# A change to a kernel

A Trainium2 kernel in raw Bass. Each change is traced through the code before it is run; then its result is given, and at the end why.

## The inputs

From the reference program:

~~~python
kernel_name = 'mk_xattn_seq_d1_seqx_r8_e6c2ed'
_drawn_inputs = setup_inputs
def setup_inputs(seed: int=0):
    np.random.seed(seed)
    _w = jnp.asarray
    def _rec_inputs():
        import jax
        import jax.numpy as jnp
        _rk = jax.random.key(seed)
        x = -0.0002928 + 1 * jax.random.normal(jax.random.fold_in(_rk, 1), (16, 100, 128), jnp.float32)
        _lenS = 100 - jax.random.randint(jax.random.fold_in(_rk, 7), (16,), 0, max(1, 100 // 4) + 1, jnp.int32)
        _lenS2 = 1444 - jax.random.randint(jax.random.fold_in(_rk, 8), (16,), 0, max(1, 1444 // 4) + 1, jnp.int32)
        _ctx_1024P = jax.random.normal(jax.random.fold_in(_rk, 11), (16, 16, 128), jnp.float32)
        _ctx_1024c = jax.random.dirichlet(jax.random.fold_in(_rk, 511), 0.3 * jnp.ones((16,), jnp.float32), (16, 1444))
        _ctx_1024t = jnp.einsum('bsk,bkd->bsd', _ctx_1024c, _ctx_1024P)
        _ctx_1024t = _ctx_1024t * jax.lax.rsqrt(jnp.mean(jnp.square(_ctx_1024t)) + 1e-12) * 0.953939
        ctx_1024 = -1.39393e-06 + 0.999914 * (_ctx_1024t + 0.3 * jax.random.normal(jax.random.fold_in(_rk, 611), (16, 1444, 128), jnp.float32))
        return (x, ctx_1024)
    x, ctx_1024 = _rec_inputs()
    def _L0_xattn_setup():
        import jax, jax.numpy as jnp
        import numpy as np
        B, L, D_E = (2, 256, 128)
        H, D_Q = (16, 64)
        EPS = 1e-05
        key = jax.random.key(seed)
        ks = jax.random.split(key, 12)
        s_in = 1.0 / np.sqrt(D_E)
        s_mid = 1.0 / np.sqrt(H * D_Q)
        return {'pre_q': jax.random.normal(ks[0], (B, L, D_E), jnp.float32), 'pre_k': jax.random.normal(ks[1], (B, L, D_E), jnp.float32), 'Wq': jax.random.normal(ks[2], (D_E, H * D_Q), jnp.float32) * s_in, 'bq': jnp.zeros((H * D_Q,), jnp.float32), 'Wk': jax.random.normal(ks[3], (D_E, H * D_Q), jnp.float32) * s_in, 'bk': jnp.zeros((H * D_Q,), jnp.float32), 'Wv': jax.random.normal(ks[4], (D_E, H * D_Q), jnp.float32) * s_in, 'bv': jnp.zeros((H * D_Q,), jnp.float32), 'Wo': jax.random.normal(ks[5], (H * D_Q, D_E), jnp.float32) * s_mid, 'bo': jnp.zeros((D_E,), jnp.float32), 'gamma': jnp.ones((D_E,), jnp.float32), 'beta': jnp.zeros((D_E,), jnp.float32)}
    _L0_xattn_all = _L0_xattn_setup()
    _L0_xattn_in = {k: v for k, v in _L0_xattn_all.items() if k in ('Wq', 'bq', 'Wk', 'bk', 'Wv', 'bv', 'Wo', 'bo', 'gamma', 'beta')}
    del _L0_xattn_all
    return {'x': x, 'ctx_1024': ctx_1024, 'L0_xattn_Wq': _L0_xattn_in['Wq'], 'L0_xattn_bq': _L0_xattn_in['bq'], 'L0_xattn_Wk': _L0_xattn_in['Wk'], 'L0_xattn_bk': _L0_xattn_in['bk'], 'L0_xattn_Wv': _L0_xattn_in['Wv'], 'L0_xattn_bv': _L0_xattn_in['bv'], 'L0_xattn_Wo': _L0_xattn_in['Wo'], 'L0_xattn_bo': _L0_xattn_in['bo'], 'L0_xattn_gamma': _L0_xattn_in['gamma'], 'L0_xattn_beta': _L0_xattn_in['beta']}
def setup_inputs(seed=0):
    import zlib
    import numpy as np
    out = dict(_drawn_inputs(seed))
    spreads = {'L0_xattn_bq': (0.0, 0.417),
     'L0_xattn_bk': (0.0, 0.8),
     'L0_xattn_bv': (0.0, 0.1),
     'L0_xattn_bo': (0.0, 0.1),
     'L0_xattn_gamma': (1.0, 0.2),
     'L0_xattn_beta': (0.0, 0.1)}
    factors = {}
    for name, (base, spread) in spreads.items():
        noise = np.random.default_rng([zlib.crc32(name.encode()), seed]).standard_normal(out[name].shape)
        drawn = base * np.exp(spread * noise) if base else spread * noise
        out[name] = jnp.asarray(drawn.astype(out[name].dtype))
    for name, factor in factors.items():
        out[name] = (out[name] * factor).astype(out[name].dtype)
    return out
~~~

## The kernel

This version passes the check below. Parts that the changes do not touch are left out, as marked.

~~~python
from contextlib import ExitStack
import concourse.bass as bass
from concourse import mybir
ALU = mybir.AluOpType
ACT = mybir.ActivationFunctionType
AX = mybir.AxisListType
F32 = mybir.dt.float32
F16 = mybir.dt.float16
P = 128
HEAD_DIM = 64
EPS = 1e-5
C_RANGE = 2.0 ** 5
C_SUM_RANGE = 2.0 ** 12
AX_RANGE = 2.0 ** 14
O_PART = 2.0 ** -5
# ... lines 16 to 18 left out
def cross_attention_kernel(nc, x, ctx_in, Wq, bq, Wk, bk, Wv, bv, Wo, bo, gamma, beta, out):
    B, QL, D = x.shape
# ... lines 21 to 24 left out
    ROWS = H * QL
    KT = -(-KL // P)
    KTAIL = KL - (KT - 1) * P
    assert 3 * KTAIL <= P and B % 2 == 0
    WHOLE, HALF = divmod(ROWS, P)
    assert HALF == P // 2 and WHOLE % 2 == 0
    IN_PAIR = 2 * WHOLE + 1
# ... lines 32 to 34 left out
    N = IN_PAIR * (B // 2)
# ... lines 36 to 39 left out
    FIRST_PARTS = 2
# ... lines 41 to 44 left out
    TG = 4
    NT = KT // TG
    HG = 4
    NG = H // HG
    XG = 4
    NX = B // XG
    RING = 8
    P32S = 2
    UNSCALES = 4
    SCALE = float(HEAD_DIM) ** -0.5
    G_AT = 1
    G_AT_FIRST = 4
    LOAD_AT = 1
    STORE_AT = 2
    CHI_AT = (4, 6, 7)
    FIN_AT = 6
    SUM_AT = (5, 8)
    TOTAL_AT = 9
    SUMS = 2
    CT_HI_AT = 7
# ... lines 65 to 70 stand in the diff
        return IN_PAIR * (b // 2) + MIXED * (b % 2)
    def last_tile(b):
        return first_tile(b) + WHOLE
    def segments(n):
        pair, i = divmod(n, IN_PAIR)
        if i < MIXED:
            return ((2 * pair, P * i, P, 0),)
        if i == MIXED:
            return ((2 * pair, P * WHOLE, HALF, 0), (2 * pair + 1, 0, HALF, HALF))
        return ((2 * pair + 1, HALF + P * (i - MIXED - 1), P, 0),)
    def unit(n):
        pair, i = divmod(n, IN_PAIR)
        u, place = divmod(i, 2) if i < MIXED else (MIXED // 2, 0) if i == MIXED else divmod(i + 1, 2)
        return UNITS * pair + u, place
    def tiles_of(u):
# ... lines 86 to 88 left out
    def results_of(u):
# ... lines 90 to 92 left out
        b, row, rows, at = segments(tiles[0])[0]
# ... lines 94 to 97 left out
    def window(n):
        pair, i = divmod(n, IN_PAIR)
        return (2 * pair, i) if i < MIXED else (2 * pair + 1, i - MIXED)
    def halves(n):
        return 16 * (n // 2 + 1)
    def results_taken(b, rows):
        for u in range(unit(first_tile(b))[0], unit(last_tile(b))[0] + 1):
            for i, (owner, row, count, at) in enumerate(results_of(u)):
                if owner == b and row + count >= rows:
                    return results_before(u) + i + 1
    def in_parts(b):
        return FIRST_PARTS <= b < B - 1
    def turns(n):
        return 16 * (n // LOS + 1)
    with ExitStack() as es:
        def sb(name, shape, dt=F32):
            return es.enter_context(nc.sbuf_tensor(name, shape, dt))
        def sem(name):
            return es.enter_context(nc.semaphore(name))
# ... lines 117 to 121 left out
        c_hi = sb("c_hi", [P, 2, KT, D], F16)
        c_lo = sb("c_lo", [P, 2, KT, D], F16)
        ct_hi = sb("ct_hi", [P, 2, KT * P], F16)
        ct_lo = sb("ct_lo", [P, 2, KT * P], F16)
        c_raw = sb("c_raw", [P, 2, KT, D])
        ident = sb("ident", [P, P])
        ident_part = sb("ident_part", [P, 2, P])
# ... lines 129 to 133 left out
        x16 = early_sb[:, 2:4].rearrange("p i c e -> p (i c e)").bitcast(F16)[:, 0:2 * B * QL].rearrange(
            "p (b i q) -> p b i q", i=2, q=QL)
        late_sb = sb("late_sb", [P, PAIRS, P])
        wo_sb = late_sb
        z, zn, zg, y = [late_sb[0:QL, 2 * i:2 * i + 2, :] for i in range(4)]
        bv_sb = sb("bv_sb", [P, PAIRS])
        ax_parts = sb("ax_parts", [P, 2, NG])
        ax_max = sb("ax_max", [P, 2])
        ax_top = sb("ax_top", [P, 2])
# ... lines 143 to 148 left out
        x_sb = sb("x_sb", [QL, B, D])
        xT = sb("xT", [P, B, QL])
        a_sb = sb("a_sb", [P, H, P])
        m_sb = sb("m_sb", [P, H, P])
        m16 = a_sb[:, :, :].rearrange("p h e -> p (h e)").bitcast(F16).rearrange("p (h i e) -> p h i e", i=2, e=P)
        o16 = xT[:, :, :].rearrange("p b q -> p (b q)").bitcast(F16).rearrange("p (i r) -> p i r", i=2)
        m_parts = sb("m_parts", [P, 2])
        m_max = sb("m_max", [P, 1])
        m_top = sb("m_top", [P, 1])
        m_un = sb("m_un", [P, 1])
        m_scale = sb("m_scale", [P, 1])
        fin_un = sb("fin_un", [P, 2])
# ... lines 161 to 164 left out
        c_tail = sb("c_tail", [P, 2, D], F16)
        unused = sb("unused", [P, KT // SUMS * D + 256], mybir.dt.bfloat16)
        c_max = sb("c_max", [P, NT + 2])
        c_scaled = sb("c_scaled", [P, TG * D])
        alpha = sb("alpha", [P, 2])
        unscale = sb("unscale", [P, UNSCALES])
        g_raw = sb("g_raw", [P, H, QL])
        g_hi = sb("g_hi", [P, 2, ROWS], F16)
        g_lo = sb("g_lo", [P, 2, ROWS], F16)
        p32 = sb("p32", [P, P32S, SCOREW])
        bq_pairs = sb("bq_pairs", [P, PAIRS, 2])
        nmax = sb("nmax", [P, RING])
        psums = sb("psums", [P, RING])
        rsum = sb("rsum", [P, RING])
        rinv = sb("rinv", [P, RING])
# ... lines 180 to 185 stand in the diff
        rstd = sb("rstd", [QL, 2])
        mhalf = sb("mhalf", [QL, 1])
        ps = es.enter_context(nc.psum_tensor("ps", [P, 8, 512], F32))
        O_BANK, JOB_BANK = 6, 7
        s_w = [[sem(f"w_loaded{i}_{half}") for half in range(2)] for i in range(3)]
        s_small = sem("small_loaded")
        s_wo = sem("wo_loaded")
        s_x = [sem(f"x_loaded{i}") for i in range(2)]
        s_c = [sem(f"context_loaded{i}") for i in range(2)]
        s_bq = sem("bq_loaded")
        s_bvl = sem("bv_loaded")
        s_top = sem("context_max_spread")
        s_axt = sem("ax_max_spread")
        s_part_id = sem("identity_over_range_ready")
# ... lines 200 to 212 left out
        s_xres = sem("residual_ready")
        s_mc = sem("m_partition_max")
        s_mt = sem("m_max_spread")
        s_ma = sem("m_max")
# ... lines 217 to 223 left out
        s_fu = sem("output_unscale_ready")
# ... lines 225 to 228 left out
        s_axa = sem("ax_max")
# ... lines 230 to 236 left out
        s_us = sem("unscale_ready")
# ... lines 238 to 247 left out
        s_gv = sem("queries_copied")
        s_part = sem("queries_hi_ready")
        s_gs = sem("queries_split")
        s_sc = sem("scores_ready")
        s_nm = sem("neg_max_ready")
        s_exp = sem("exp_ready")
        s_rs = sem("row_sum_ready")
        s_ri = sem("row_inverse_ready")
        s_hi = sem("p_hi_ready")
        s_pt = sem("p_hi_tail_ready")
        s_lo = sem("p_lo_ready")
        s_th = [sem(f"p_hi_transposed{i}") for i in range(2)]
        s_tl = [sem(f"p_lo_transposed{i}") for i in range(LOS)]
# ... lines 261 to 266 stand in the diff
        s_vp = sem("var_plus_eps_ready")
        s_rd = sem("rstd_ready")
        s_zn = sem("normed_ready")
        s_zg = sem("gamma_applied")
        s_y = sem("y_ready")
        s_out = [sem(f"stored{i}") for i in range(2)]
        J_A, J_X, J_B = 4, 6, 7
        J_G = J_B + 2
        J_V0, J_V1, J_M0, J_M1, J_M2, J_M3, J_X1, J_X2, J_X3, J_R = range(J_G + NG, J_G + NG + 10)
        N_PRO = J_R + 1
        J_M = (J_M0, J_M1, J_M2, J_M3)
        A_JOBS = (J_A, J_A + 1, J_B, J_B + 1)
        BANKS = {J_X: 0, J_B: O_BANK, J_B + 1: JOB_BANK, J_G: 1, J_G + 1: 2, J_G + 2: 3, J_G + 3: 4,
# ... lines 280 to 291 left out
        MTOP_AT = IN_PAIR + TOP_AT
        M16_AT = MTOP_AT + 1
        RESIDUALS = 2
        WARM_UP = 12
        SUM_ORDER = [("context", 1, 0), ("context", 1, 1), ("a", 0, 0), ("a", 0, 1)]
        for n in range(N):
            w, r = window(n)
            if r in SUM_AT and w + 2 < B:
                SUM_ORDER.append(("context", w + 2, SUM_AT.index(r)))
            for name, at in (("x", X_SUM_AT), ("m", M_SUM_AT)):
                if n in at:
                    SUM_ORDER.append((name, 0, at.index(n)))
        def summed(name, b, i):
            return SUM_ORDER.index((name, b, i)) + 1
        def job_bank(k):
            return ps[:, BANKS.get(k, k if k < J_X else JOB_BANK), :]
# ... lines 308 to 317 left out
        def split(bank, n, w):
            return bank[:, 0:n * w].rearrange("p (n w) -> p n w", w=w)
        block = es.enter_context(nc.Block())
        @block.sync
        def _(sp):
            def load_context(b, g):
# ... lines 324 to 327 left out
                if g == NT - 1:
# ... lines 329 to 335 left out
            for g in range(NT):
                load_context(0, g)
            sp.dma_start(x_sb[:, 0:XG, :], x[0:XG, :, :].rearrange("b q d -> q b d")).then_inc(s_x[0], 16)
# ... lines 339 to 341 left out
            for g in range(NT):
                load_context(1, g)
            sp.dma_start(x_sb[:, XG:B, :], x[XG:B, :, :].rearrange("b q d -> q b d")).then_inc(s_x[1], 16)
            def transpose_context_hi(b):
                par = b % 2
                sp.wait_ge(s_chi, NT * (b + 1))
# ... lines 348 to 351 left out
            def transpose_context_lo(b):
                par = b % 2
                if b == 0:
                    sp.wait_ge(s_clf, NT)
                else:
                    sp.wait_ge(s_cl, NT * b)
# ... lines 358 to 381 left out
            for n in range(N + 1):
# ... lines 383 to 387 left out
                w, r = window(n)
                if LOAD_AT <= r < LOAD_AT + NT and w + 2 < B:
# ... lines 390 to 392 left out
                if r == CT_HI_AT and w + 1 < B:
                    transpose_context_hi(w + 1)
                if r == (CT_LO_AT if w else CT_LO_AT_FIRST) and w + 1 < B:
# ... lines 396 to 398 left out
            store(B - 2)
            store(B - 1)
            for par in range(2):
                sp.wait_ge(s_out[par], 16 * (B // 2))
        @block.tensor
        def _(pe):
# ... lines 405 to 409 left out
                elif k == J_X1:
                    pe.wait_ge(s_gv, NG)
                elif k == J_R:
                    pe.wait_ge(s_gv, 2 * NG)
                return job_bank(k)
            def half_rows(h):
                return slice(HEAD_DIM * (h % 2), HEAD_DIM * (h % 2) + HEAD_DIM)
            def project_queries(bank, b, g):
                for c in range(HG):
                    mm = pe.matmul(bank[:, c * QL:(c + 1) * QL], a_sb[:, HG * g + c, :], xT[:, b, :],
                                   start=True, stop=True)
                return mm
            def project_out_16(bank, heads):
# ... lines 423 to 429 stand in the diff
                for c in range(HG):
                    for a_part, x_part in ((0, 0), (1, 0), (0, 1)):
                        mm = pe.matmul(bank[:, c * QL:(c + 1) * QL], a16[:, HG * g + c, a_part, :], x16[:, b, x_part, :],
                                       start=(a_part + x_part == 0), stop=(x_part == 1))
                return mm
            def project_out(bank, par, heads):
                for h in heads:
                    mm = pe.matmul(bank[0:QL, 0:P], o_t[:, par, h * QL:(h + 1) * QL], m_sb[:, h, :],
                                   start=(h == 0), stop=(h == H - 1), skip_group_check=True)
                return mm
            def transpose_weights(i, half, k):
                bank = take(k)
                pe.wait_ge(s_w[i][half], 16)
                for c in range(4):
                    col = (4 * half + c) * P
                    mm = pe.transpose(bank[:, c * P:(c + 1) * P], w_raw[i][:, col:col + P], ident[:, :])
                mm.then_inc(s_fill, 1)
            def transpose_x(g, k):
                bank = take(k)
                pe.wait_ge(s_x[0 if g == 0 else 1], 16)
                for c in range(XG):
                    mm = pe.transpose(bank[:, c * QL:(c + 1) * QL], x_sb[:, XG * g + c, :], ident[0:QL, 0:QL])
                return mm
# ... lines 453 to 462 left out
            def head_products(lhs, rhs, g, k):
                bank = take(k)
                for c, h in enumerate(range(H)[every_other(g)]):
                    mm = pe.matmul(bank[:, c * P:(c + 1) * P], lhs[half_rows(h), h // 2, :],
                                   rhs[half_rows(h), h // 2, :], start=True, stop=True)
                mm.then_inc(s_fill, 1)
            def query_bias(bank):
                pe.wait_ge(s_bq, 32)
                for c in range(PAIRS):
                    mm = pe.matmul(bank[:, XG * QL + 2 * c:XG * QL + 2 * c + 2], w_t[1][:, c, :], bq_pairs[:, c, :],
                                   start=True, stop=True)
                return mm
            def spread(column):
                return column.to_broadcast([P, P])
# ... lines 477 to 487 stand in the diff
                pe.transpose(ps[:, JOB_BANK, 0:P], ident[:, :], ident[:, :])
            for half in range(2):
                for i in range(2):
                    transpose_weights(i, half, 2 * half + i)
            for k in range(4):
                emptied(pe, k)
            head_products_by_two(w_t[0], w_t[1], 0, J_A)
            query_bias(take(J_X))
            transpose_x(0, J_X).then_inc(s_fill, 1)
            spread_context_max(job_bank(J_G + 2), 0)
            head_products_by_two(w_t[0], w_t[1], 2, J_B)
            for k in (J_A, J_A + 1, J_X):
                emptied(pe, k)
            for g in range(NG):
                if g == 2:
                    emptied(pe, J_B)
                    emptied(pe, J_B + 1)
                    pe.wait_ge(s_us, 1)
# ... lines 506 to 528 left out
            def scores(n):
                bank = 3 * (n % 2)
                for b, row, rows, at in segments(n):
                    if n == first_tile(b):
                        pe.wait_ge(s_cth[b % 2], 16 * (b // 2 + 1))
                    g = (row + rows - 1) // (HG * QL)
                    if b == 0 and g == 0:
                        pe.wait_ge(s_gf, 1)
                    elif row == 0 or g > (row - 1) // (HG * QL):
# ... lines 538 to 542 left out
                for part in range(3):
                    for k in range(3):
                        a, e = KEYW * k, min(KEYW * k + KEYW, KL)
                        for b, row, rows, at in segments(n):
                            if part == 2 and k == 0 and n == first_tile(b):
                                pe.wait_ge(s_ctl[b % 2], 16 * (b // 2 + 1))
                            g = (g_hi, g_lo, g_hi)[part][:, b % 2, row:row + rows]
                            ct = (ct_hi, ct_hi, ct_lo)[part][:, b % 2, a:e]
                            mm = pe.matmul(ps[at:at + rows, bank + k, 0:e - a], g, ct, start=(part == 0), stop=(part == 2))
                mm.then_inc(s_sc, 1)
            def weigh_hi(u, tiles, first):
# ... lines 554 to 557 left out
                for b, row, rows, at in results_of(u):
                    if first and tiles_of(u)[0] == first_tile(b):
                        pe.wait_ge(s_chl, b + 1)
                    weigh_part(u, b, rows, at, [(c, pt_hi, t) for t in tiles for c in (c_hi, c_lo)], first, False)
            def weigh_lo(u):
                for n in tiles_of(u):
                    pe.wait_ge(s_tl[n % LOS], turns(n))
                for b, row, rows, at in results_of(u):
                    weigh_part(u, b, rows, at, [(c_hi, pt_lo, t) for t in range(KT - 1)] + [(c_tail, pt_lo, KT - 1)],
                               False, True).then_inc(s_pv, 1)
            def weigh_mixed(u):
                n, = tiles_of(u)
                pe.wait_ge(s_ot, results_before(u))
                for b, row, rows, at in results_of(u):
# ... lines 572 to 574 left out
                    weigh_part(u, b, rows, at, [(c, pt_hi, t) for t in range(KT - 1) for c in (c_hi, c_lo)], True, False)
                    pe.wait_ge(s_tl[n % LOS], turns(n))
                    weigh_part(u, b, rows, at, [(c_hi, pt_lo, t) for t in range(KT - 1)] + [(c_tail, pt_lo, KT - 1)],
                               False, True).then_inc(s_pv, 1)
            def weigh_part(u, b, rows, at, products, first, last):
                out_t = ps[:, O_BANK, at:at + rows]
                for i, (c, pt, t) in enumerate(products):
                    weights = c_tail[:, b % 2, :] if c is c_tail else c[:, b % 2, t, :]
                    moving = pt[:, u % PTS, 0, t, at:at + rows] if rows < P else pt[:, u % PTS, :, t, :]
                    mm = pe.matmul(out_t if rows < P else split(out_t, 2, P), weights, moving, start=(first and i == 0),
                                   stop=(last and i == len(products) - 1))
                return mm
# ... lines 587 to 598 left out
            def job(n):
                w, r = window(n)
                bank = ps[:, JOB_BANK, :]
                for k in ONCE.get(n, ()):
                    once(k)
                if n == FIRST_TOP:
                    emptied(pe, J_M1)
                    spread_context_max(bank, 1)
                b, g = w + 1, r - (G_AT if w else G_AT_FIRST)
                if 0 <= g < NG and b < B:
                    if g > 0:
                        pe.wait_ge(s_gv, NG * (b - 1) + g)
                    elif b == 2:
# ... lines 612 to 617 stand in the diff
                        if b == 3 and g == 0:
                            pe.wait_ge(s_16, NG + NX)
                        project_queries_16(bank, b, g).then_inc(s_gj, 1)
                g = r - FIN_AT
                if 0 <= g < NG and w > 0:
                    if g == 0:
                        if w == 1:
                            emptied(pe, J_R)
                            for k in J_M:
                                emptied(pe, k)
                        if b < B:
                            pe.wait_ge(s_gv, NG * b)
                        else:
                            pe.wait_ge(s_z, B - 2)
                        if in_parts(w - 1):
                            pe.wait_ge(s_ml, NG)
                        else:
                            pe.wait_ge(s_ot, RESULTS * w)
                    if in_parts(w - 1):
                        pe.wait_ge(s_os, NG * (w - 1 - FIRST_PARTS) + g + 1)
                        mm = project_out_16(bank, range(HG * g, HG * (g + 1)))
                    else:
# ... lines 640 to 653 stand in the diff
                    spread_ax_max(bank)
            def heads_in(u):
                return sum(rows for v in range(u) for b, row, rows, at in results_of(v) if b == B - 1) // QL
            def project_last(done, u):
                pe.wait_ge(s_ot, results_before(u))
                project_out(ps[:, JOB_BANK, :], (B - 1) % 2, range(done, heads_in(u)))
                return heads_in(u)
            for n in range(N + 2):
                if n < N:
                    if n == 0:
                        for k in (J_X, J_G, J_G + 1):
                            emptied(pe, k)
                    if n == 1:
# ... lines 667 to 675 left out
            pe.wait_ge(s_z, B - 1)
# ... lines 677 to 680 left out
            pe.wait_ge(s_ot, 2 * RESULTS * (B // 2))
            project_out(ps[:, JOB_BANK, :], (B - 1) % 2, range(done, H)).then_inc(s_fin, 1)
        def empty_prologue(eng, k, s_done, copy, scaled):
            eng.wait_ge(s_fill, k + 1)
            bank = job_bank(k)
            if k < J_A:
                last = copy(w_t[k % 2][:, 4 * (k // 2):4 * (k // 2) + 4, :], split(bank, 4, P))
            elif k in A_JOBS:
                last = scaled(a_sb[:, every_other(A_JOBS.index(k)), :], split(bank, HG, P), SCALE)
            elif k == J_X:
                last = copy(xT[:, 0:XG, :], split(bank, XG, QL))
            elif k in (J_V0, J_V1):
                half = 0 if k == J_V0 else 4
                last = copy(w_t[2][:, half:half + 4, :], split(bank, 4, P))
            elif k == J_R:
                last = copy(rows_b[:, :, :], split(bank, 3, P))
            elif k in J_M:
                last = scaled(m_sb[:, every_other(J_M.index(k)), :], split(bank, HG, P), 1.0 / P_RANGE)
            else:
                g = 1 + (J_X1, J_X2, J_X3).index(k)
                last = copy(xT[:, XG * g:XG * g + XG, :], split(bank, XG, QL))
            last.then_inc(s_done, 1)
        def finish_rows(eng, b):
            par = b % 2
            eng.wait_ge(s_rd, b + 1)
            eng.tensor_scalar(zn[:, par, :], z[:, par, :], mv[:, par, 0:1], rstd[:, par:par + 1], ALU.subtract,
                              ALU.mult).then_inc(s_zn, 1)
            eng.wait_ge(s_zn, b + 1)
            eng.tensor_tensor(zg[:, par, :], zn[:, par, :], rows_b[0:QL, 1, :], ALU.mult).then_inc(s_zg, 1)
# ... lines 710 to 712 left out
            eng.tensor_tensor(y[:, par, :], zg[:, par, :], rows_b[0:QL, 2, :], ALU.add).then_inc(s_y, 1)
        def query_columns(g):
            return slice(HG * QL * g, HG * QL * (g + 1))
# ... lines 716 to 718 left out
        def _(dve):
            scaled = lambda o, i, by: dve.tensor_scalar(o, i, by, None, ALU.mult)
# ... lines 721 to 724 left out
            dve.memset(c_max[:, NT:NT + 1], C_LEAST).then_inc(s_cleast, 1)
# ... lines 726 to 728 left out
            def context_max(g):
                if g == 0:
                    dve.wait_ge(s_c[0], context_landed(0))
                dve.tensor_reduce(c_max[:, g:g + 1], c_raw[:, 0, TG * g:TG * g + TG, :].rearrange("p t d -> p (t d)"),
                                  AX.X, ALU.max, apply_absolute_value=True).then_inc(s_am, 1)
                if g == NT - 1:
                    dve.wait_ge(s_cleast, 1)
                    dve.wait_ge(s_am, NT)
                    dve.tensor_reduce(c_max[:, NT + 1:NT + 2], c_max[:, 0:NT + 1], AX.X, ALU.max).then_inc(s_cm, 1)
            def context_total(b):
                dve.wait_ge(s_sum, summed("context", b, SUMS - 1))
                dve.wait_ge(s_top, b)
                dve.tensor_reduce(c_max[:, NT + 1:NT + 2], c_max[:, NT - SUMS:NT + 1], AX.X, ALU.add).then_inc(s_cm, 1)
            def context_scale(b, bank):
                dve.wait_ge(s_top, b + 1)
                if b > 1:
                    dve.wait_ge(s_chl, b - 1)
                if b >= UNSCALES:
# ... lines 747 to 753 stand in the diff
                heads = slice(HG * g, HG * g + HG)
                by = unscale[:, b % UNSCALES:b % UNSCALES + 1] if b < 3 else g_un_b[:, b % 2:b % 2 + 1]
                return dve.scalar_tensor_tensor(
                    out=g_raw[:, heads, :], in0=split(bank, HG, QL), scalar=by,
                    in1=gb_b[:, b % 2, heads].unsqueeze(2).to_broadcast([P, HG, QL]), op0=ALU.mult, op1=ALU.add)
            empty(0)
            empty(2)
            empty(J_A)
            for g in range(NT):
                context_max(g)
            context_scale(0, job_bank(J_G + 2))
            for g in range(NT):
                tiles = slice(TG * g, TG * g + TG)
                dve.wait_ge(s_chi, g + 1)
                dve.scalar_tensor_tensor(out=c_lo[:, 0, tiles, :].rearrange("p t d -> p (t d)"),
                                         in0=c_raw[:, 0, tiles, :].rearrange("p t d -> p (t d)"), scalar=alpha[:, 0:1],
                                         in1=c_hi[:, 0, tiles, :].rearrange("p t d -> p (t d)"),
                                         op0=ALU.mult, op1=ALU.subtract).then_inc(s_clf, 1)
            dve.wait_ge(s_gsc, 1)
            for g in range(NG):
                dve.wait_ge(s_fill, J_G + g + 1)
                copy_queries(0, g, job_bank(J_G + g)).then_inc(s_evd, 1)
                if g == 1:
                    dve.memset(ps[:, 2, LASTW:KEYW], NEVER).then_inc(s_never, 1)
                    dve.wait_ge(s_part, 1)
                    dve.tensor_tensor(g_lo[:, 0, query_columns(0)], query_group(0), g_hi[:, 0, query_columns(0)],
                                      ALU.subtract).then_inc(s_gf, 1)
            emptied(dve, J_A + 1)
# ... lines 782 to 788 stand in the diff
                dve.tensor_tensor(g_un[:, :], ax_un[:, 0:1], ax_un[:, 1:2], ALU.mult).then_inc(s_axs, 1)
# ... lines 790 to 796 stand in the diff
                dve.reciprocal(m_scale[:, :], m_un[:, :]).then_inc(s_ms, 1)
            def row_max(n):
                bank = 3 * (n % 2)
                dve.wait_ge(s_sc, n + 1)
                dve.tensor_reduce(nmax[:, n % RING:n % RING + 1], ps[:, bank:bank + 3, 0:KEYW], AX.XY, ALU.max,
                                  negate=True).then_inc(s_nm, 1)
            def row_inverse(n):
                i = n % RING
                dve.wait_ge(s_exp, n + 1)
                dve.tensor_scalar(rsum[:, i:i + 1], psums[:, i:i + 1], 1.0 / P_RANGE, None, ALU.mult).then_inc(s_rs, 1)
                dve.wait_ge(s_rs, n + 1)
                dve.reciprocal(rinv[:, i:i + 1], rsum[:, i:i + 1]).then_inc(s_ri, 1)
            def lo_part(n):
                par, i = n % 2, n % RING
                dve.wait_ge(s_hi, n + 1)
                if n >= LOS:
                    dve.wait_ge(s_tl[n % LOS], turns(n - LOS))
                dve.scalar_tensor_tensor(out=p_lo[:, n % LOS, 0:KL], in0=p32[:, n % P32S, 0:KL], scalar=rinv[:, i:i + 1],
                                         in1=p_hi[:, par, 0:KL], op0=ALU.mult, op1=ALU.subtract).then_inc(s_lo, 1)
            def take_queries(b, g):
                dve.wait_ge(s_gj, NG * (b - 1) + g + 1)
                dve.wait_ge(s_gsc, b + 1)
                dve.wait_ge(s_gs, NG * (b - 1) + g)
# ... lines 820 to 835 stand in the diff
                dve.bn_aggr(mv[:, par, :], stats[:, par, :]).then_inc(s_ag, 1)
            for n in range(N + 1):
                if n < N:
                    row_max(n)
                if n < LAG:
                    for k in ONCE.get(n, ()):
                        if k in BY_VECTOR:
                            empty(k)
                if n == FIRST_TOP - 2:
                    context_total(1)
                if n >= 1:
                    lo_part(n - 1)
                if n == N:
                    break
                w, r = window(n)
                if r == TOTAL_AT and w + 2 < B:
                    context_total(w + 2)
                if n == AX_TOTAL_AT:
                    dve.wait_ge(s_sum, summed("x", 0, 1))
                    dve.tensor_reduce(ax_max[:, :], ax_parts[:, :, :], AX.X, ALU.add).then_inc(s_axc, 1)
                if n == M_TOTAL_AT:
# ... lines 857 to 863 stand in the diff
                        if k in BY_VECTOR:
                            empty(k)
                if n == FIRST_TOP:
                    context_scale(1, ps[:, JOB_BANK, :])
                g = r - (G_AT if w else G_AT_FIRST)
                if 0 <= g < NG and w + 1 < B:
                    take_queries(w + 1, g)
                if r == (TOP_AT if w else TOP_AT_FIRST) and w + 2 < B:
                    context_scale(w + 2, ps[:, JOB_BANK, :])
                if n == AX_AT:
                    parts_scale()
                if n == MTOP_AT:
                    m_parts_scale()
            take_rows(B - 1)
            finish_rows(dve, B - 1)
        @block.scalar
        def _(act):
            for half in range(2):
                cols = slice(half * D_H // 2, (half + 1) * D_H // 2)
                act.dma_start(w_raw[1][:, cols], Wk[:, cols]).then_inc(s_w[1][half], 16)
            act.wait_ge(s_bqz, 1)
            for i in range(2):
                rows = slice(HEAD_DIM * i, HEAD_DIM * i + HEAD_DIM)
                act.dma_start(bq_pairs[rows, :, i:i + 1], bq.rearrange("(c i p o) -> i p c o", i=2, p=HEAD_DIM, o=1)[i],
                              allow_slow_non_contiguous=True).then_inc(s_bq, 16)
            act.wait_ge(s_ident, 1)
            act.activation(table[:, :], ident[:, 0:1], ACT.Exp)
# ... lines 891 to 893 left out
            def context_hi(b, g):
# ... lines 895 to 899 left out
                act.activation(c_hi[:, b % 2, tiles, :], c_raw[:, b % 2, tiles, :], ACT.Copy,
                               scale=alpha[:, b % 2:b % 2 + 1]).then_inc(s_chi, 1)
            for k in (1, 3, J_A + 1, J_X):
                empty(k)
            act.activation(gb_sb[:, :], job_bank(J_X)[:, XG * QL:XG * QL + H], ACT.Copy, scale=SCALE).then_inc(s_gb, 1)
            for g in range(NT):
# ... lines 906 to 911 left out
            def magnitudes(place, rows, data, total):
                if place > 1:
                    act.wait_ge(s_sum, place - 1)
                act.activation(unused[0:rows, 0:data.shape[1]], data, ACT.Abs, accum_out=total).then_inc(s_sum, 1)
            def context_sum(b, i):
# ... lines 917 to 920 left out
                magnitudes(summed("context", b, i), P, c_raw[:, b % 2, tiles, :].rearrange("p t d -> p (t d)"),
                           c_max[:, NT - SUMS + i:NT - SUMS + i + 1])
# ... lines 923 to 928 left out
            def x_sum(i):
                act.wait_ge(s_x[1], 16)
                act.wait_ge(s_axz, 1)
                magnitudes(summed("x", 0, i), QL, x_sb[:, B // 2 * i:B // 2 * (i + 1), :].rearrange("p b d -> p (b d)"),
                           ax_parts[0:QL, 1, i:i + 1])
# ... lines 934 to 938 left out
            def exponentials(n):
# ... lines 940 to 944 left out
                act.activation(p32[:, n % P32S, :].rearrange("p (k w) -> p k w", w=KEYW), ps[:, bank:bank + 3, 0:KEYW],
                               ACT.Exp, bias=nmax[:, i:i + 1], accum_out=psums[:, i:i + 1]).then_inc(s_exp, 1)
            def hi_part(n):
                par, i = n % 2, n % RING
                act.wait_ge(s_ri, n + 1)
                if n > 1:
                    act.wait_ge(s_th[par], halves(n - 2))
                act.activation(p_hi[:, par, 0:KL], p32[:, n % P32S, 0:KL], ACT.Copy, scale=rinv[:, i:i + 1]).then_inc(s_hi, 1)
            def hi_tail(n):
                par, i = n % 2, n % RING
                if n >= LOS:
                    act.wait_ge(s_tl[n % LOS], turns(n - LOS))
# ... lines 957 to 962 stand in the diff
                    if row == 0 and b > 1:
                        act.wait_ge(s_fin, b - 1)
                    act.activation(o_t[:, b % 2, row:row + rows], ps[:, O_BANK, at:at + rows], ACT.Copy,
                                   scale=O_PART if in_parts(b) else unscale[:, b % UNSCALES:b % UNSCALES + 1]).then_inc(s_ot, 1)
            def take_results(n):
                if n - LAG < N and len(tiles_of(unit(n - LAG)[0])) == 1:
                    take_result(unit(n - LAG)[0])
                if n > LAG and unit(n - LAG - 1)[1] == 0 and len(tiles_of(unit(n - LAG - 1)[0])) == 2:
                    take_result(unit(n - LAG - 1)[0])
            for i in range(SUMS):
                context_sum(1, i)
            a_sum(0)
            for n in range(N + LAG):
# ... lines 976 to 987 left out
                if n >= N:
                    continue
                hi_part(n)
                w, r = window(n)
                if r in CHI_AT and w + 1 < B:
                    context_hi(w + 1, CHI_AT.index(r))
                if r in SUM_AT and w + 2 < B:
                    context_sum(w + 2, SUM_AT.index(r))
                for at, total in ((X_SUM_AT, x_sum), (M_SUM_AT, m_sum)):
                    if n in at:
                        total(at.index(n))
                if n >= LAG:
# ... lines 1000 to 1005 stand in the diff
                    act.activation(a16[:, HG * g:HG * g + HG, 0, :], a_sb[:, HG * g:HG * g + HG, :], ACT.Copy,
                                   scale=ax_scale[:, 0:1]).then_inc(s_16h, 1)
                elif X16_AT <= n < X16_AT + NX:
                    g = n - X16_AT
                    if g == 0:
                        for k in range(J_V0, N_PRO):
                            emptied(act, k)
                    act.activation(x16[:, XG * g:XG * g + XG, 0, :], xT[:, XG * g:XG * g + XG, :], ACT.Copy,
                                   scale=ax_scale[:, 1:2]).then_inc(s_16h, 1)
                if M16_AT <= n < M16_AT + NG:
                    g = n - M16_AT
                    act.wait_ge(s_ms, 1)
                    if g == 0:
                        act.wait_ge(s_16, NG)
                    act.activation(m16[:, HG * g:HG * g + HG, 0, :], m_sb[:, HG * g:HG * g + HG, :], ACT.Copy,
                                   scale=m_scale[:, :]).then_inc(s_mh, 1)
        @block.gpsimd
        def _(pool):
            pool.memset(ident[:, :], 0.0).then_inc(s_id0, 1)
            pool.wait_ge(s_id0, 1)
            pool.affine_select(out=ident[:, :], in_=ident[:, :], compare_op=ALU.not_equal, fill=1.0, base=0,
# ... lines 1027 to 1029 left out
            for i, top in enumerate((C_RANGE, C_SUM_RANGE)):
                pool.tensor_scalar(ident_part[:, i, :], ident[:, :], 1.0 / top, 1.0, ALU.mult, ALU.mult).then_inc(s_part_id, 1)
# ... lines 1032 to 1036 left out
            def query_scales(b):
                un = unscale[:, b % UNSCALES:b % UNSCALES + 1]
# ... lines 1039 to 1041 left out
                if b > 2:
                    pool.wait_ge(s_axs, 2)
                    pool.tensor_scalar(g_un_b[:, b % 2:b % 2 + 1], g_un[:, :], un, 1.0, ALU.mult, ALU.mult)
                pool.tensor_scalar(gb_b[:, b % 2, :], gb_sb[:, :], un, 1.0, ALU.mult, ALU.mult).then_inc(s_gsc, 1)
# ... lines 1046 to 1053 left out
            def split_results(b, g):
                pool.wait_ge(s_ot, results_taken(b, HG * QL * (g + 1)))
                if g == 0 and b > FIRST_PARTS:
                    pool.wait_ge(s_fin, b)
                cols = query_columns(g)
                pool.tensor_copy(o16[:, 0, cols], o_t[:, b % 2, cols]).then_inc(s_oh, 1)
                pool.wait_ge(s_oh, NG * (b - FIRST_PARTS) + g + 1)
                pool.tensor_tensor(o16[:, 1, cols], o_t[:, b % 2, cols], o16[:, 0, cols], ALU.subtract).then_inc(s_os, 1)
            def output_scale(b):
                pool.wait_ge(s_mu, 1)
                if b > FIRST_PARTS + 1:
                    pool.wait_ge(s_z, b - 1)
                pool.tensor_scalar(fin_un[:, b % 2:b % 2 + 1], unscale[:, b % UNSCALES:b % UNSCALES + 1], m_un[:, :], 1.0 / O_PART,
                                   ALU.mult, ALU.mult).then_inc(s_fu, 1)
            def leave_m_lo(g):
                heads, at = slice(HG * g, HG * g + HG), c_scaled[:, :].rearrange("p (n w) -> p n w", w=P)
# ... lines 1070 to 1072 left out
                pool.tensor_scalar(at, m_sb[:, heads, :], m_scale[:, :], 1.0, ALU.mult, ALU.mult).then_inc(s_mw, 1)
                pool.wait_ge(s_mw, g + 1)
                pool.tensor_tensor(m16[:, heads, 1, :], at, m16[:, heads, 0, :], ALU.subtract).then_inc(s_ml, 1)
# ... lines 1076 to 1082 left out
            def context_lo(b):
                par = b % 2
                pool.wait_ge(s_al, b + 1)
                for g in range(NT):
                    tiles = slice(TG * g, TG * g + TG)
                    if NT * b + g > NT:
                        pool.wait_ge(s_cl, NT * (b - 1) + g)
                    pool.tensor_scalar(c_scaled[:, :], c_raw[:, par, tiles, :].rearrange("p t d -> p (t d)"),
                                       alpha[:, par:par + 1], 1.0, ALU.mult, ALU.mult).then_inc(s_cs, 1)
                    pool.wait_ge(s_cs, NT * (b - 1) + g + 1)
                    pool.wait_ge(s_chi, NT * b + g + 1)
                    pool.tensor_tensor(c_lo[:, par, tiles, :].rearrange("p t d -> p (t d)"), c_scaled[:, :],
                                       c_hi[:, par, tiles, :].rearrange("p t d -> p (t d)"), ALU.subtract).then_inc(s_cl, 1)
                pool.wait_ge(s_cl, NT * b)
                context_tail(b)
            def inverse_deviation(b):
                par = b % 2
                pool.wait_ge(s_ag, b + 1)
                pool.tensor_scalar(vpe[:, par:par + 1], mv[:, par, 1:2], EPS, None, ALU.add).then_inc(s_vp, 1)
                pool.wait_ge(s_vp, b + 1)
                pool.tensor_tensor(rstd[:, par:par + 1], vpe[:, par:par + 1], mhalf[:, :], ALU.pow).then_inc(s_rd, 1)
            def leave_lo(i, raw, parts, scale):
                n, w = raw.shape[1], raw.shape[2]
                at = c_scaled[:, 0:n * w].rearrange("p (n w) -> p n w", w=w)
                if i:
                    pool.wait_ge(s_16, i)
                pool.tensor_scalar(at, raw, scale, 1.0, ALU.mult, ALU.mult).then_inc(s_16s, 1)
                pool.wait_ge(s_16s, i + 1)
                pool.tensor_tensor(parts[:, :, 1, :], at, parts[:, :, 0, :], ALU.subtract).then_inc(s_16, 1)
# ... lines 1112 to 1117 left out
            pool.wait_ge(s_clf, NT)
# ... lines 1119 to 1122 left out
            def residual(i):
# ... lines 1124 to 1127 left out
                rows = x_sb[:, RESIDUALS * i:RESIDUALS * (i + 1), :]
                pool.tensor_tensor(rows, rows, rows_b[0:QL, 0:1, :].to_broadcast([QL, RESIDUALS, D]), ALU.add).then_inc(s_xres, 1)
            for w in range(B):
                b = w + 1
                if b < B:
# ... lines 1133 to 1135 left out
                for g in range(NG):
                    if w == FIRST_PARTS + 1:
                        leave_m_lo(g)
                    if g < NG - 1 and in_parts(w - 1):
                        split_results(w - 1, g)
                    if b < B:
# ... lines 1142 to 1148 left out
                if w == FIRST_PARTS + 1:
                    pool.wait_ge(s_ml, NG)
                if in_parts(w - 1):
                    split_results(w - 1, NG - 1)
                    output_scale(w - 1)
                if b < B:
# ... lines 1155 to 1165 left out
            inverse_deviation(B - 1)
# ... lines 1167 to 1187 left out
~~~

## The check

Each version is built for the chip and then run in the instruction-level simulator with its race detector on. The run must end, and the outputs must be finite and agree with the reference within bounds. A version can fail by a data race, a semaphore race, a deadlock, NaN or inf, wrong values, a read of memory that it has not written, or a refusal by the build. The simulator fills memory that was never written with NaN and refuses most reads of bytes that still belong to an earlier tile. The race detector takes semaphore waits and drains, with what follows from them, as order. Queue order serves between TensorE's matmuls and transposes, except in the row-tile case below; on another engine it does not order a compute instruction's write after an earlier compute instruction's read, whatever the distance. It also counts as data races, when nothing orders them, two engines on one PSUM bank and 32-partition quadrant, reads included; two matmuls from different row tiles of one tiling mode into one bank and quadrant; and two Pool instructions in which different Q7 cores both read or both write the same 16 partitions, the cores being counted from each operand's start partition. A wait on an engine's compute instruction covers its earlier compute instructions. Most reads of SBUF or PSUM bytes last written under another tensor's name are refused, padding included.

## Change 1, to the kernel above

~~~diff
--- before.py
+++ after.py
@@ -65,6 +65,7 @@
     CT_LO_AT = 8
     CT_LO_AT_FIRST = 9
     ROWS_AT = 9
+    BACK_AT = 10
     TOP_AT = 10
     TOP_AT_FIRST = 11
     def first_tile(b):
@@ -180,6 +181,7 @@
         o_t = sb("o_t", [P, 2, ROWS])
         w_all = o_t[:, :, :].rearrange("p a r -> p (a r)")
         w_raw = [w_all[:, i * D_H:(i + 1) * D_H] for i in range(3)]
+        out_t = sb("out_t", [P, 2, QL])
         stats = sb("stats", [QL, 2, 6])
         mv = sb("mv", [QL, 2, 2])
         vpe = sb("vpe", [QL, 2])
@@ -261,6 +263,8 @@
         s_pv = sem("pv_ready")
         s_ot = sem("o_t_ready")
         s_fin = sem("output_projected")
+        s_of = sem("projected_columns_copied")
+        s_bk = sem("projected_rows_turned_back")
         s_z = sem("residual_added")
         s_st = sem("stats_ready")
         s_ag = sem("mean_var_ready")
@@ -423,7 +427,7 @@
                 for h in heads:
                     rows = slice(QL * h, QL * (h + 1))
                     for i, j in ((0, 0), (1, 0), (0, 1)):
-                        mm = pe.matmul(bank[0:QL, 0:D], o16[:, i, rows], m16[:, h, j, :], start=(h == 0 and i == j),
+                        mm = pe.matmul(bank[:, 0:QL], m16[:, h, j, :], o16[:, i, rows], start=(h == 0 and i == j),
                                        stop=(h == H - 1 and j == 1))
                 return mm
             def project_queries_16(bank, b, g):
@@ -477,11 +481,11 @@
             def spread_context_max(bank, b):
                 pe.wait_ge(s_cm, b + 1)
                 pe.wait_ge(s_part_id, 2)
-                pe.matmul(bank[:, 0:P], spread(c_max[:, NT + 1:NT + 2]), ident_part[:, min(b, 1), :], start=True, stop=True).then_inc(s_top, 1)
+                pe.matmul(bank[:, 2 * P:3 * P], spread(c_max[:, NT + 1:NT + 2]), ident_part[:, min(b, 1), :], start=True, stop=True).then_inc(s_top, 1)
             def spread_ax_max(bank):
                 pe.wait_ge(s_axc, 1)
                 for i in range(2):
-                    mm = pe.matmul(bank[:, (1 + i) * P:(2 + i) * P], spread(ax_max[:, i:i + 1]), ident[:, :], start=True, stop=True)
+                    mm = pe.matmul(bank[:, i * P:(1 + i) * P], spread(ax_max[:, i:i + 1]), ident[:, :], start=True, stop=True)
                 mm.then_inc(s_axt, 1)
             pe.wait_ge(s_ident, 1)
             for _ in range(WARM_UP):
@@ -612,6 +616,8 @@
                         pe.wait_ge(s_axa, 1)
                     else:
                         pe.wait_ge(s_us, b + 1)
+                        if b > 2:
+                            pe.wait_ge(s_z, b - 2)
                     if b < 3:
                         project_queries(bank, b, g).then_inc(s_gj, 1)
                     else:
@@ -640,14 +646,15 @@
                         mm = project_out(bank, (w - 1) % 2, range(HG * g, HG * (g + 1)))
                     if g == NG - 1:
                         mm.then_inc(s_fin, 1)
+                if r == BACK_AT and w > 0 and in_parts(w - 1):
+                    pe.wait_ge(s_of, w - FIRST_PARTS)
+                    pe.transpose(bank[0:QL, P:2 * P], out_t[:, (w - 1) % 2, :], ident[:, :]).then_inc(s_bk, 1)
                 if r == (TOP_AT if w else TOP_AT_FIRST) and w + 2 < B:
-                    if w > 0:
-                        pe.wait_ge(s_z, w)
-                    else:
+                    if w == 0:
                         emptied(pe, J_X3)
                     if n == MTOP_AT:
                         pe.wait_ge(s_mc, 1)
-                        pe.matmul(bank[:, P:2 * P], spread(m_max[:, :]), ident[:, :], start=True, stop=True).then_inc(s_mt, 1)
+                        pe.matmul(bank[:, 3 * P:4 * P], spread(m_max[:, :]), ident[:, :], start=True, stop=True).then_inc(s_mt, 1)
                     spread_context_max(bank, w + 2)
                 if n == AX_AT:
                     pe.wait_ge(s_us, 3)
@@ -747,7 +754,7 @@
                     dve.wait_ge(s_z, b - UNSCALES + 1)
                     dve.wait_ge(s_ot, RESULTS * (b - UNSCALES + 1))
                 un = unscale[:, b % UNSCALES:b % UNSCALES + 1]
-                dve.tensor_reduce(un, bank[:, 0:P], AX.X, ALU.max).then_inc(s_us, 1)
+                dve.tensor_reduce(un, bank[:, 2 * P:3 * P], AX.X, ALU.max).then_inc(s_us, 1)
                 dve.wait_ge(s_us, b + 1)
                 dve.reciprocal(alpha[:, b % 2:b % 2 + 1], un).then_inc(s_al, 1)
             def copy_queries(b, g, bank):
@@ -782,7 +789,7 @@
             dve.memset(ps[:, 5, LASTW:KEYW], NEVER).then_inc(s_never, 1)
             def parts_scale():
                 dve.wait_ge(s_axt, 1)
-                dve.tensor_reduce(ax_top[:, :], split(ps[:, JOB_BANK, P:], 2, P), AX.X, ALU.max).then_inc(s_axa, 1)
+                dve.tensor_reduce(ax_top[:, :], split(ps[:, JOB_BANK, :], 2, P), AX.X, ALU.max).then_inc(s_axa, 1)
                 dve.wait_ge(s_axa, 1)
                 dve.tensor_scalar(ax_un[:, :], ax_top[:, :], C_LEAST, 1.0 / AX_RANGE, ALU.max, ALU.mult).then_inc(s_axu, 1)
                 dve.wait_ge(s_axu, 1)
@@ -790,7 +797,7 @@
                 dve.reciprocal(ax_scale[:, :], ax_un[:, :]).then_inc(s_axs, 1)
             def m_parts_scale():
                 dve.wait_ge(s_mt, 1)
-                dve.tensor_reduce(m_top[:, :], ps[:, JOB_BANK, P:2 * P], AX.X, ALU.max).then_inc(s_ma, 1)
+                dve.tensor_reduce(m_top[:, :], ps[:, JOB_BANK, 3 * P:4 * P], AX.X, ALU.max).then_inc(s_ma, 1)
                 dve.wait_ge(s_ma, 1)
                 dve.tensor_scalar(m_un[:, :], m_top[:, :], C_LEAST, 1.0 / AX_RANGE, ALU.max, ALU.mult).then_inc(s_mu, 1)
                 dve.wait_ge(s_mu, 1)
@@ -820,16 +827,16 @@
                 copy_queries(b, g, ps[:, JOB_BANK, :]).then_inc(s_gv, 1)
             def take_rows(b):
                 par = b % 2
-                dve.wait_ge(s_fin, b + 1)
+                if in_parts(b):
+                    dve.wait_ge(s_bk, b - FIRST_PARTS + 1)
+                    at = P
+                else:
+                    dve.wait_ge(s_fin, b + 1)
+                    at = 0
                 dve.wait_ge(s_xres, b // RESIDUALS + 1)
                 if b > 1:
                     dve.wait_ge(s_y, b - 1)
-                if in_parts(b):
-                    dve.wait_ge(s_fu, b - FIRST_PARTS + 1)
-                    dve.scalar_tensor_tensor(out=z[:, par, :], in0=ps[0:QL, JOB_BANK, 0:D], scalar=fin_un[0:QL, par:par + 1],
-                                             in1=x_sb[:, b, :], op0=ALU.mult, op1=ALU.add).then_inc(s_z, 1)
-                else:
-                    dve.tensor_tensor(z[:, par, :], ps[0:QL, JOB_BANK, 0:D], x_sb[:, b, :], ALU.add).then_inc(s_z, 1)
+                dve.tensor_tensor(z[:, par, :], ps[0:QL, JOB_BANK, at:at + D], x_sb[:, b, :], ALU.add).then_inc(s_z, 1)
                 dve.wait_ge(s_z, b + 1)
                 dve.bn_stats(stats[:, par, :], z[:, par, :]).then_inc(s_st, 1)
                 dve.wait_ge(s_st, b + 1)
@@ -857,7 +864,7 @@
                     dve.wait_ge(s_sum, summed("m", 0, 1))
                     dve.tensor_reduce(m_max[:, :], m_parts[:, :], AX.X, ALU.add).then_inc(s_mc, 1)
                 row_inverse(n)
-                if r == ROWS_AT and w > 0:
+                if w > 0 and r == (BACK_AT if in_parts(w - 1) else ROWS_AT):
                     take_rows(w - 1)
                 if n >= LAG:
                     for k in ONCE.get(n, ()):
@@ -957,6 +964,11 @@
                 tail = p32[:, n % P32S, (KT - 1) * P:KL].unsqueeze(1).to_broadcast([P, 2, KTAIL])
                 act.activation(p_lo[:, n % LOS, KL:KL + 2 * KTAIL].rearrange("p (i k) -> p i k", i=2), tail, ACT.Copy,
                                scale=rinv[:, i:i + 1]).then_inc(s_pt, 1)
+            def columns_out(b):
+                act.wait_ge(s_fin, b + 1)
+                act.wait_ge(s_fu, b - FIRST_PARTS + 1)
+                act.activation(out_t[:, b % 2, :], ps[:, JOB_BANK, 0:QL], ACT.Copy,
+                               scale=fin_un[:, b % 2:b % 2 + 1]).then_inc(s_of, 1)
             def take_result(u):
                 for i, (b, row, rows, at) in enumerate(results_of(u)):
                     act.wait_ge(s_pv, results_before(u) + len(results_of(u)))
@@ -1000,6 +1012,8 @@
                     for k in ONCE.get(n, ()):
                         if k in BY_SCALAR:
                             empty(k)
+                if r == ROWS_AT and w > 0 and in_parts(w - 1):
+                    columns_out(w - 1)
                 if A16_AT <= n < A16_AT + NG:
                     g = n - A16_AT
                     act.wait_ge(s_axs, 2)
~~~

### Trace

1. Hunks in order.
- `BACK_AT = 10`, equal to `TOP_AT`.
- New `out_t` [128, 2, 100] fp32, 800 bytes a partition.
- New semaphores `s_of`, `s_bk`.
- `project_out_16`: operands swapped, output `bank[:, 0:QL]` of bank 7.
- Context spread moves to columns 256:384, ax spread to 0:256.
- PE query jobs at g = 0, b > 2, gain `wait_ge(s_z, b - 2)`.
- PE transposes `out_t` into `bank[0:QL, 128:256]` at r = 10, waits `s_of`, increments `s_bk`. The wait `s_z >= w` is removed. The m spread moves to 384:512.
- DVE reads in `context_scale`, `parts_scale`, `m_parts_scale` follow the new columns.
- `take_rows` waits `s_bk`, reads columns 128:256, loses the `s_fu` wait and the scale, and runs at r = 10 for in-parts batches.
- ACT `columns_out` copies bank 7 columns 0:100 to `out_t`, at r = 9.

2. Constants. With 16 heads, ROWS = 1600, WHOLE = 12, IN_PAIR = 25, N = 200. `MIXED` is left out; `segments` uses row `P * WHOLE` at `i == MIXED`, which fits MIXED = 12. Even windows have r = 0..11, odd windows r = 0..12. Window 1 is n = 12..24, window 2 is n = 25..36. `in_parts(b)` holds for b = 2..14.

3. Operands and values. Stationary `m16[:, h, j, :]` is [128, 128] fp16, moving `o16[:, i, rows]` is [128, 100] fp16, the result [128, 100] fp32 in one bank. The transpose takes [128, 100] fp32 to [100, 128] with the full `ident`. ACT reads PSUM and writes SBUF, both legal. Is `fin_un` right as a scale along features? It is `unscale * m_un / O_PART`, and both factors are maxima of a spread matmul, so equal on all 128 partitions, all of which `output_scale` writes. `out_t` is written whole by `columns_out` before `s_of`. The values hold.

4. Moved columns. Writers and readers agree: context 256:384, ax 0:256 (`split(bank, 2, P)`), m 384:512. In the prologue the spread lies in `job_bank(J_G + 2)`, read by `context_scale(0, ...)` at the same columns and reused after `pe.wait_ge(s_us, 1)`. The projection group runs at r = 6..9; the next `start=True` in bank 7 comes at r = 10, after its last matmul, so no accumulation bits are cleared early.

5. New counts. `s_of`: b = 2 gives 1, and PE at w = 3 waits `w - FIRST_PARTS` = 1; w = 15 waits 13 for b = 14. `s_bk`: DVE waits `b - FIRST_PARTS + 1`, 1 for b = 2, 13 for b = 14. Each has one incrementing engine. `s_z >= b - 2` is waited at w = b - 1, r = 1, and take_rows(b - 2) would bring the count to b - 1; the wait b - 2 = w - 1 is met by take_rows(w - 2), run in window w - 1. That is the last take_rows before the wait, so the count is reachable and correct.

6. Deadlock? ACT at r = 9 waits `s_fin >= b + 1` after `hi_part(n)`. PE's job(n) at r = 9 needs `s_os`, as DVE's former wait at r = 9 did indirectly. PE's job at r = 10 waits `s_of`, which needs job r = 9 and Pool's `output_scale`. The order of scores and job in the PE loop is left out. No cycle appears in the printed lines.

7. The removed wait, windows 1 and 2. Here b = w - 1 is 0 or 1, not in parts. DVE at r = 9 runs `dve.tensor_tensor(z..., ps[0:QL, JOB_BANK, 0:D], ...)` after `s_fin`. PE at r = 10 writes bank 7 columns 256:384 on all 128 partitions, now without `wait_ge(s_z, w)`. The Trainium skill, "PSUM — Partial Sum Buffer", states that disjoint columns of one bank and quadrant still collide. Does another wait order the pair? `spread_context_max(bank, w + 2)` waits `s_cm >= w + 3`, met by `context_total(w + 2)` at r = `TOTAL_AT` = 9. In the DVE loop that call stands before `row_inverse(n)` and `take_rows`, so it covers only earlier DVE instructions. At n = `MTOP_AT` = 35 (w = 2, r = 10) `s_mc` comes from `M_TOTAL_AT`, whose value is left out. An indirect chain would need the increment of the DVE instruction that reads in take_rows at n (r = 9), or of a later DVE compute instruction: `row_max(n + 1)` and `row_inverse(n + 1)` are such later ones. PE would have to wait, directly or through others, on such an instruction before job(n + 1), as a wait on exp(n + 1) or a transpose of tile n + 1 would. Those PE loop lines are left out. The passing code's explicit `s_z` wait suggests no such chain, but this suspicion stays open.

8. Window 3, r = 10 (b = 2, n = 47). PE issues, in order: wait `s_of >= 1`; transpose into bank 7, `.then_inc(s_bk, 1)`; then, since r == TOP_AT and w + 2 = 5 < 16, `spread_context_max(bank, 5)` with waits `s_cm >= 6` and `s_part_id >= 2`, then a matmul into `bank[:, 2 * P:3 * P]`, incrementing `s_top`.
DVE at r = 10 runs `take_rows(2)`: waits `s_bk >= 1`, `s_xres`, `s_y >= 1`, then reads `ps[0:100, 7, 128:256]`. Only afterwards does `context_scale(5, ...)` wait `s_top >= 6`.

9. Is the spread matmul ordered against that read? The read waits for the transpose, which precedes the matmul in PE's queue, so `s_bk` does not cover the matmul. `s_xres` and `s_y` come from Pool or DVE work that precedes it. In the other direction, the matmul waits only `s_cm`, raised at r = 9, before the read, and `s_part_id`; nothing lies between transpose and matmul that could wait on `s_z`, and all those lines are printed in the diff. Partitions 0..99 span quadrants 0 to 3, and the matmul writes all four. A PE write and a DVE read on bank 7 stand unordered, and both are released by the same transpose. This recurs for w = 3..13; for w = 14, 15 no spread follows.

10. Remaining accesses. ACT's read in `columns_out` follows `s_fin` and precedes the transpose through `s_of`; DVE touches bank 7 last at take_queries r = 4, covered by PE's `s_gv >= NG * b`. The write to `out_t[:, b % 2]` after the transpose of b - 2 is covered by `s_fin >= b + 1`, a later PE instruction. The next window's query job waits `s_us`, raised after take_rows. In window 14 take_rows(13) has no such follower: window 15 waits `s_z >= B - 2` = 14, which is exactly take_rows(13).

11. Forecast. Build, values, counts and progress hold in the printed lines. The bank conflict of step 9 is unordered on every schedule, first at n = 47; the open case of step 7 could be reported earlier, in window 1, and is of the same kind. The version is expected to fail by a data race on PSUM bank 7.

Verdict before the run: it fails with a data race (chance of passing: 4 in 100).

### Result

The version failed with a data race.

~~~text
PsumBankConflict: PSUM bank conflict (core 0): DVE READ(ps) and the earlier PE WRITE(ps) both use PSUM bank 7, partitions 0-31, and nothing orders them: the earlier instruction is PE instruction #763 and engine DVE is only synchronized with PE instructions through #737.
Prior Instruction I-2636 :  PE Matmult wait:S[identity_over_range_ready]>=2 out=[dt.float32@ps_set+3840:[[4096, 128], [1, 128]]] in=[dt.float32@ident_part_set+128:[[256, 128], [1, 128]], dt.float32@c_max_set+4:[[5, 128], [0, 128]]] start_tensor_calc=True stop_tensor_calc=True tile_size=(128, 128) tile_position=(0, 0)  update:S[context_max_spread]++1
Current Instruction I-10450 : DVE TensorTensor wait:S[residual_ready]>=1 out=[dt.float32@late_sb_set:[[1024, 100], [1, 128]]] in=[dt.float32@ps_set+3584:[[4096, 100], [1, 128]], dt.float32@x_sb_set:[[2048, 100], [1, 128]]] op=AluOpType.add  update:S[residual_added]++1
~~~

## Trying a fix

Step 7 left this case open; the message decides it. The DVE read starts at `ps_set+3584`, bank 7 column 0, and its `x_sb_set` operand has no offset, so it is `take_rows(0)` at n = 21. The PE write at +3840 is column 256, the context spread; the next one is `spread_context_max(bank, 3)` at n = 22. DVE is synchronized with PE only through #737; the write is #763. The line that set it off is the dropped `pe.wait_ge(s_z, w)`. Window 2 has the same gap, the m spread included, and step 9 shows it for windows 3 to 13. A repair can hold both spreads until `take_rows(w - 1)` has read. Restoring the wait after the transpose does so everywhere; other columns would not.

~~~diff
--- before.py
+++ after.py
@@ -651,5 +651,7 @@
                     pe.transpose(bank[0:QL, P:2 * P], out_t[:, (w - 1) % 2, :], ident[:, :]).then_inc(s_bk, 1)
                 if r == (TOP_AT if w else TOP_AT_FIRST) and w + 2 < B:
-                    if w == 0:
+                    if w > 0:
+                        pe.wait_ge(s_z, w)
+                    else:
                         emptied(pe, J_X3)
                     if n == MTOP_AT:
~~~

`take_rows(w - 1)` raises `s_z` to w, so the wait orders its read before both spreads. From window 3 on, the transpose is issued first and releases that read, and DVE calls `take_rows` before `context_scale`, so the printed lines show no cycle. The risk is that PE now waits within the same n for DVE, whose `row_inverse(n)` needs ACT's exponentials; left-out loop order could make that a deadlock, but likely does not. Chance of passing: 84 in 100.

The patched version passed the check.

The run passes, and no deadlock arises from PE waiting within one n for DVE, the risk that the forecast weighed with a guess at left-out loop order; the patched version was not run on a chip. The wait cures the fault and keeps the swapped projection. The sentence above that window 2 has the same gap rests on `M_TOTAL_AT`, whose value is left out: were it 35, `take_rows(1)` at n = 34 would come before the DVE reduction that raises `s_mc`, and the wait on `s_mc` would order both spreads of that window after the read. The message shows window 1 only. The query jobs' `pe.wait_ge(s_z, b - 2)` now adds no order, since `s_z >= w` was waited one window earlier.

## Why change 1 failed

The rule goes by bank and 32-partition quadrant, not by address, as the check and the Trainium skill, "PSUM — Partial Sum Buffer", say. By that page, an overlap on a chip raises a collision error and can corrupt the read (not run).

Before the change `pe.wait_ge(s_z, w)` ordered the pair. What stayed does not: `s_cm >= 4` comes from `context_total(3)`, which DVE issues before `take_rows(0)`.

The trace in hindsight. The verdict rested on another conflict than the one reported. Step 9's pair, the spread against the read behind `s_bk` from n = 47, is unordered in the printed lines, but the failing run stopped before it, and the patched version closes both pairs at once, so no run showed it alone. The reported pair is the one step 7 left open because PE loop lines are left out. The result settles that doubt: no indirect chain orders the spread after `take_rows(0)`. Step 11 allowed that this case could come first. Steps 2, 6 and 7 rested on left-out lines: `MIXED`, the PE loop order, `M_TOTAL_AT`.

To carry over. When a change moves PSUM users to disjoint columns of one bank and drops a wait, check every two accesses by different engines to that bank and quadrant, reads included. Include the trips that still take the old path, here the batches outside `in_parts`.
